# A change to a kernel

A Trainium2 kernel in raw Bass. Each change is traced through the code before it is run; then its result is given, and at the end why.

## The inputs

From the reference program:

~~~python
kernel_name = 'mk_audio_tower_d1_tok_aud1d1024_r4_7cfa3a'
~~~

The reference program's inputs, by name, type and shape:

~~~text
x: float32 [64, 2048]
L0_tok_W_h: float32 [32, 1024]
L0_tok_b_h: float32 [1024]
L0_tok_W_o: float32 [1024, 256]
L0_tok_b_o: float32 [256]
L0_tok_W_r: float32 [32, 256]
L0_tok_b_r: float32 [256]
L0_ffn_wqkv: float32 [2, 256, 1536]
L0_ffn_q_scale: float32 [2, 64]
L0_ffn_k_scale: float32 [2, 64]
L0_ffn_wo: float32 [2, 512, 256]
L0_ffn_ln_g: float32 [2, 256]
L0_ffn_ln_b: float32 [2, 256]
L0_ffn_w1: float32 [2, 256, 1364]
L0_ffn_b1: float32 [2, 1364]
L0_ffn_w2: float32 [2, 682, 256]
L0_ffn_b2: float32 [2, 256]
~~~

## The kernel

This version passes the check below. Parts that the changes do not touch are left out, as marked.

~~~python
from contextlib import ExitStack
import numpy as np
import concourse.bass as bass
from concourse import mybir
F32 = mybir.dt.float32
F32R = mybir.dt.float32r
BF16 = mybir.dt.bfloat16
ALU = mybir.AluOpType
ACT = mybir.ActivationFunctionType
AX_X = mybir.AxisListType.X
P = 128
ROWS, LENGTH = 64, 2048
PATCH = 16
TOKENS = LENGTH // PATCH
D = 256
KD = D // P
MID = 1024
KM = MID // P
IH, IHD = 16, 16
HEADS, HD = 8, 64
INNER = HEADS * HD
KI = INNER // P
HID = int(D * 4 * 2 / 3)
KH = -(-HID // P)
HTAIL = HID - (KH - 1) * P
HPAD = KH * P
BIAS_ROW = 64
DEPTH = 2
GROUP = 4
GROUPS = ROWS // GROUP
GT = GROUP * TOKENS
STACK = 3 * PATCH + 2 * (PATCH + 2)
EPS = 1e-5
MASKED = -1e30
def need(eng, sem, n):
    if not isinstance(n, int) or n > 0:
        eng.wait_ge(sem, n)
# ... lines 38 to 59 left out
        "neg_half": m.sb("neg_half", [P, IH]),
# ... lines 61 to 65 left out
def min_int(n, bound):
    return min(n, bound) if isinstance(n, int) else n
def run_eights(eng, count, depth, body, loop=True):
    head = -(-(depth + 2) // 8) * 8 if loop else count
# ... lines 70 to 80 left out
def front(nc, c, weights, tables, x, W_h, b_h, W_o, b_o, W_r, b_r, h_out, n_out):
    NW = MID + D
    ROWS_W = 2 * PATCH + 2
    W = 2 * IHD
    OUT, STAT, CENT, SCORE, WEIGH, TURN, DONE, STORE = 8, 9, 10, 11, 12, 13, 13, 14
    with ExitStack() as space:
# ... lines 87 to 110 left out
        E = n.sb("E", [P, 2, 4, 512])
# ... lines 112 to 131 left out
        banks = c["banks"]
# ... lines 133 to 137 left out
        ps_h = banks[:, 7, 0:D]
# ... lines 139 to 142 left out
        hid_ps, tanh_done, hid_done, hi_done, lo_done, h_ps, h_done = [m.sem(k) for k in (
            "hid_ps", "tanh_done", "hid_done", "hi_done", "lo_done", "h_ps", "h_done")]
# ... lines 145 to 186 left out
        def front_pool(pool):
# ... lines 188 to 206 left out
            pool.affine_select(out=c["ident_b"][:], in_=c["ident_b"][:], compare_op=ALU.not_equal, fill=1.0,
                               base=0, pattern=[[-1, P]], channel_multiplier=1).then_inc(made, 1)
# ... lines 209 to 229 left out
            def body(t, i, u, on):
# ... lines 231 to 245 left out
                    pool.tensor_tensor(rstd[:, slot:slot + 1], var[:], c["neg_half"][:, 0:1], ALU.pow
                                       ).then_inc(s["rstd"], 1)
# ... lines 248 to 256 left out
                    pool.tensor_tensor(rstd2[:, slot:slot + 1], var2[:], c["neg_half"][:, 0:1], ALU.pow
                                       ).then_inc(s["rstd2"], 1)
# ... lines 259 to 267 left out
        def front_scalar(act):
# ... lines 269 to 275 left out
            def body(t, i, u, on):
# ... lines 277 to 297 left out
                if on(SCORE):
# ... lines 299 to 301 left out
                    act.activation(topT[:], ps_turn[:, 0], ACT.Copy).then_inc(s["mT_ready"], 1)
                if on(4):
                    tanh(t, 0)
                if on(SCORE):
                    for g in range(2):
                        need(act, s["shifted"], b + 1)
                        need(act, s["outT_ps"], b - 1)
                        act.activation(E[:, (u - SCORE) % 2, 2 * g:2 * g + 2], ps_S[:, 2 * g:2 * g + 2], ACT.Exp
                                       ).then_inc(s["exp_done"], 1)
                if on(4):
                    tanh(t, 1)
                if on(WEIGH):
# ... lines 314 to 316 left out
                    act.activation(outT[:], ps_turn, ACT.Copy).then_inc(s["outT_ready"], 1)
            return run_eights(act, ROWS, STORE, body)
        def front_vector(dve):
# ... lines 320 to 334 left out
            def body(t, i, u, on):
                if isinstance(t, int) and t == 2:
                    dve.wait_ge(wo_in, 16)
                    dve.tensor_scalar(wo_hi[:], wo[:], 0.5, None, ALU.mult).then_inc(wo_split, 1)
# ... lines 339 to 384 left out
                if on(STAT):
# ... lines 386 to 388 left out
                    dve.tensor_scalar(v1[:, slot, :, 0:IHD],
                                      h[:, (u - STAT) % 8].rearrange("p (h d) -> p h d", d=IHD), mv[:, slot, 0:1],
                                      rstd[:, slot:slot + 1], ALU.subtract, ALU.mult).then_inc(s["norm"], 1)
# ... lines 392 to 401 left out
        def front_tensor(pe):
            pe.wait_ge(made, 1)
            def hidden(t, i, u, half):
                b, k = 2 * (t - 4) + half, 2 * (u % 4) + half
                if k == 0:
                    need(pe, xT_ready, 2 * i + u // 4)
                if k == 6 and b > 6:
                    need(pe, xT_ready, min_int(2 * i + u // 4 + 1, GROUPS))
                if isinstance(t, int) and b == 0:
                    pe.wait_ge(stacked, 64)
                need(pe, hid_done, b - 1 if b < 2 * GROUP else b)
                pe.matmul(hidden_bank(t, half), w_stack[:, k * P:(k + 1) * P], xT[:, (u // 4 + 1) % 2], start=True, stop=True
                          ).then_inc(hid_ps, 1)
            def row_out(t, i, u, lo, hi):
# ... lines 416 to 424 left out
                for k in range(lo, hi):
# ... lines 426 to 429 left out
                    last = pe.matmul(ps_h, hid_lo[:, slot, k, tok], wo_hi[:, k], start=False, stop=(k == KM - 1))
                if hi == KM:
                    last.then_inc(h_ps, 1)
            def body(t, i, u, on):
                if on(SCORE):
# ... lines 435 to 437 left out
                    for j in range(4):
                        for k in range(4):
                            own = slice(W * k, W * k + W)
                            last = pe.matmul(ps_S[:, k, j * P:(j + 1) * P], cT[own, slot, j], cT[own, slot, j],
                                             start=(j == 0), stop=False, skip_group_check=True)
                    last.then_inc(s["S_ps"], 1)
                if on(TURN):
# ... lines 445 to 447 left out
                    for j in range(4):
                        last = pe.transpose(ps_out[:, 4 * j:4 * j + 4].rearrange("p h d -> p (h d)"), outT[:, j],
                                            c["ident"][:])
                    last.then_inc(s["out_ps"], 1)
                if on(CENT):
# ... lines 453 to 458 left out
                    for j in range(4):
                        last = pe.matmul(ps_turn[:, j], v1[:, slot, 4 * j:4 * j + 4].rearrange("p h d -> p (h d)"),
                                         centre[:], start=True, stop=True)
                    last.then_inc(s["cT_ps"], 1)
                if on(0) and u % 4 == 3:
# ... lines 464 to 468 left out
                    for r in range(GROUP):
                        last = pe.transpose(turned_bank(t)[0:STACK, r * P:(r + 1) * P], x_stack[:, u // 4, r].bitcast(F32),
                                            c["ident"][:])
                    last.then_inc(xT_ps, 1)
# ... lines 473 to 487 left out
                if on(SCORE):
                    b = t - SCORE
                    need(pe, s["mT_ready"], b + 1)
                    for j in range(4):
                        for k in range(4):
                            own = slice(W * k, W * k + W)
                            last = pe.matmul(ps_S[:, k, j * P:(j + 1) * P], sel[own, j], topT[own], start=False,
                                             stop=(j == 3), skip_group_check=True)
                    last.then_inc(s["shifted"], 1)
# ... lines 497 to 500 left out
                if on(WEIGH):
# ... lines 502 to 506 left out
                    for j in range(4):
                        for k in range(4):
                            last = pe.matmul(ps_turn[W * k:W * k + W, j], v1[:, slot, 4 * j + k],
                                             E[:, slot % 2, k, j * P:(j + 1) * P], start=True, stop=True,
                                             skip_group_check=True)
                    last.then_inc(s["outT_ps"], 1)
            return run_eights(pe, ROWS, STORE, body, loop=False)
        done = {"out_rows": h_ps, "rows_read": h_done, "turned": s["out_ps"], "attended": s["att_done"], "stored": stored}
        return [m, n], done, (front_sync, front_pool, front_scalar, front_vector, front_tensor)
FULL = KH - 1
WHOLE = FULL * P
# ... lines 518 to 525 stand in the diff
        if before:
# ... lines 527 to 536 stand in the diff
        self.q_scale, self.k_scale, self.cos, self.sin = q_scale, k_scale, cos, sin
        self.ln_g, self.ln_b, self.b1 = ln_g, ln_b, b1
        self.cos_s = m.sb("cos_s", [P, DEPTH, 2, 1, HD])
        self.sin_s = m.sb("sin_s", [P, DEPTH, 2, 1, HD])
        self.g_col = m.sb("g_col", [P, DEPTH, KD])
        self.b_col = m.sb("b_col", [P, DEPTH, KD])
        self.b1_col = m.sb("b1_col", [P, DEPTH, NB])
# ... lines 544 to 548 left out
    def clear(self, pool):
        pool.memset(self.b1_col[:], 0.0).then_inc(self.cleared, 1)
    def load(self, sp):
        slow = {"allow_slow_non_contiguous": True}
        for layer in range(DEPTH):
            for k, src in enumerate((self.q_scale, self.k_scale)):
                sp.dma_start(self.scales[:, layer, k], src[layer].partition_broadcast(P)).then_inc(self.loaded, 16)
# ... lines 556 to 558 left out
        for layer in range(DEPTH):
# ... lines 560 to 570 left out
    def scale(self, dve):
        half = HD // 2
        dve.wait_ge(self.loaded, 16 * (2 * DEPTH + 2))
        for layer in range(DEPTH):
            scales = self.scales[:, layer]
            dve.tensor_tensor(self.cos_s[:, layer, :, 0], self.cos_t[:], scales, ALU.mult).then_inc(self.made, 1)
            for lo, hi in ((0, half), (half, 0)):
                dve.tensor_tensor(self.sin_s[:, layer, :, 0, lo:lo + half], self.sin_t[:, :, lo:lo + half],
                                  scales[:, :, hi:hi + half], ALU.mult).then_inc(self.made, 1)
class Weights:
    PIECES = KD + 1
    STRIPS = KD * NB + KH * D // P
    def __init__(self, nc, m, wqkv, wo, w1, w2, b2):
# ... lines 584 to 590 left out
        self.a_split, self.f_split = m.sem("a_split"), m.sem("f_split")
# ... lines 592 to 612 left out
    def load_forward(self, pool, layer, piece):
        self.wait_split(pool)
        if piece < KD:
            rows = self.w1[layer, piece * P:(piece + 1) * P]
            self.clear_tail(pool, self.stage[:, TAIL * P:NB * P])
            for a in range(2):
                pool.dma_start(self.stage[:, a * WHOLE:(a + 1) * WHOLE], rows[:, a * HID:a * HID + WHOLE]
                               ).then_inc(self.loaded, 16)
                at = TAIL * P + a * G_AT
                pool.dma_start(self.stage[:, at:at + HTAIL], rows[:, a * HID + WHOLE:(a + 1) * HID]
                               ).then_inc(self.loaded, 16)
        else:
            one = G_AT + HTAIL
            tail = slice(FULL * D, KH * D)
# ... lines 627 to 629 left out
            for at in (0, G_AT):
                pool.dma_start(self.stage[at:at + HTAIL, tail], self.w2[layer, WHOLE:HID]).then_inc(self.loaded, 16)
# ... lines 632 to 634 left out
    def wait_split(self, pool):
        if self.done[0]:
            pool.wait_ge(self.a_split, self.done[0])
        if self.done[1]:
            pool.wait_ge(self.f_split, self.done[1])
# ... lines 640 to 667 left out
    def forward_part(self, pool, layer, step):
        for piece, first, strips in ((0, 3, NB), (1, 17, NB), (KD, 31, KH * D // P)):
            if step == first - 2:
                self.load_forward(pool, layer, piece)
            if first <= step < first + strips:
# ... lines 673 to 682 left out
                pool.tensor_tensor(lo[:, cols], self.stage[:, cols], hi[:, cols].bitcast(F32), ALU.subtract
                                   ).then_inc(self.f_split, 1)
                self.done = (self.done[0], self.strips)
def layers(nc, c, w, tables, first, xa, xb, out, extra):
# ... lines 687 to 689 left out
    cos_s, sin_s, g_col, b_col, b1_col = tables.cos_s, tables.sin_s, tables.g_col, tables.b_col, tables.b1_col
    with ExitStack() as ctx:
        m = Memory(nc, ctx, "attn")
        banks = c["banks"]
        ps_qk = banks[:, 0:2]
        ps_v = banks[:, 2]
# ... lines 696 to 709 left out
        add = n.sb("add", [P, 2, GROUP, D])
# ... lines 711 to 715 left out
        yn = n.sb("xn", [P, GROUP, D])
        yg = n.sb("xg", [P, KD, GT])
        yT_hi = n.sb("xT_hi", [P, 2, KD, GT], F32R)
        yT_lo = n.sb("xT_lo", [P, 2, KD, GT], F32R)
        gate = n.sb("gate", [P, 2, GT])
        gated = n.sb("gated", [P, 2, GT])
# ... lines 722 to 733 left out
        sums = m.sb("sums", [P, 2, HEADS // 2])
        rsum = m.sb("rsum", [P, 2, HEADS // 2])
        oT_hi = m.sb("oT_hi", [P, KI, P], F32R)
        oT_lo = m.sb("oT_lo", [P, KI, P], F32R)
        x_new = m.sb("x_new", [P, 2, D])
# ... lines 739 to 744 stand in the diff
        h_pads, y_pad, y_stored = [n.sem(k) for k in ("h_pads", "x_pad", "stored")]
        f = {k: n.sem(k) for k in (
            "stat", "aggr", "eps_done", "rstd_done", "norm", "xT_ps", "xg", "xT_hi", "xT_lo", "h_ps", "gate_done",
            "gated_done", "h_hi", "h_lo", "out_ps", "x_done", "sum_done")}
        XT_AT = 3
        ORDER = (0, 1, FULL) + tuple(range(2, FULL))
        with ExitStack() as only_attention:
# ... lines 752 to 759 left out
            E = ma.sb("E", [P, 2, HEADS // 2, P])
            ET = ma.sb("ET", [P, 2, HEADS // 2, P])
        with ExitStack() as only_forward:
            mf = Memory(nc, only_forward, "ffn")
            h_hi = mf.sb("h_hi", [P, 2, FULL, GT], F32R)
            h_lo = mf.sb("h_lo", [P, 2, FULL, GT], F32R)
        def rows(ap, t):
# ... lines 767 to 772 stand in the diff
                need(sp, st, 32 * (t + 1))
            local = t - layer * GROUPS
            sp.dma_start(y[1:P, u, :, 0:P], shifted(xb, local)).then_inc(y_ld[u], 16)
            sp.dma_start(y[:, u, :, P:3 * P], rows(xb, local)).then_inc(y_ld[u], 16)
# ... lines 777 to 785 left out
        def attention_sync(sp, layer, before=None):
            L = layer * ROWS
            def body(t, i, u, on):
# ... lines 789 to 805 stand in the diff
            def body(t, i, u, on):
                step = t - G if isinstance(t, int) else None
                if on(0) and step not in (0, 1):
                    load_group(sp, layer, t, i, u)
# ... lines 810 to 812 left out
                if on(2) and layer == LAST:
                    need(sp, f["sum_done"], GROUP * (t - 3))
                    sp.dma_start(add[:, u % 2], rows(extra, t - 2 - G)).then_inc(add_ld[u % 2], 16)
# ... lines 816 to 819 left out
        def group_rstd(pool, t):
            need(pool, f["eps_done"], t + 1)
            need(pool, f["norm"], GROUP * t)
            pool.tensor_tensor(rstd[:], var[:], c["neg_half"][:, 0:GROUP], ALU.pow).then_inc(f["rstd_done"], 1)
        def attention_pool(pool, layer, before=None):
            L = layer * ROWS
            def body(t, i, u, on):
                step = t - L if isinstance(t, int) else None
                if on(1):
# ... lines 829 to 832 left out
                    pool.tensor_tensor(qk[:, slot].rearrange("p a n -> p (a n)"),
                                       rot_a[:].rearrange("p a h d -> p (a h d)"),
                                       rot_b[:].rearrange("p a h d -> p (a h d)"), ALU.add).then_inc(s["roped"], 1)
                    need(pool, s["normed"], 2 * b + 2)
                    need(pool, s["exp_done"], 2 * (b - 1))
                    pool.tensor_tensor(rn[:, slot, HEADS:], ssm[:, HEADS:], c["neg_half"][:, HEADS:], ALU.pow
                                       ).then_inc(s["rn_done"], 1)
# ... lines 840 to 842 left out
                    pool.tensor_tensor(kh, kh, rn[:, slot, HEADS:].unsqueeze(2).to_broadcast([P, HEADS, HD]),
                                       ALU.mult).then_inc(s["qk_done"], 1)
                    pool.tensor_tensor(rn[:, slot, 0:HEADS], ssm[:, 0:HEADS], c["neg_half"][:, 0:HEADS], ALU.pow
                                       ).then_inc(s["rn_done"], 1)
# ... lines 847 to 853 stand in the diff
            G = layer * GROUPS
            def body(t, i, u, on):
                step = t - G if isinstance(t, int) else None
                if on(0) and step != 0:
                    group_rstd(pool, t)
                if layer < LAST and step is not None and step <= w.PIECES:
                    if step == 1:
                        pool.wait_ge(s["out_ps"], (layer + 1) * ROWS)
                    if step:
                        w.split_attention(pool, layer + 1, step - 1)
# ... lines 864 to 879 stand in the diff
                b, slot = t - 3, (u - 3) % 2
                if r == 0:
                    need(act, s["nbias_done"], b + 1)
                    need(act, s["e_ps"], 2 * b)
                for i in range(HEADS // 2):
                    h = 2 * i + r
                    last = act.activation(E[:, r, i], ps_s[:, r, i * P:(i + 1) * P], ACT.Exp,
                                          bias=nbias[:, r, i:i + 1], scale=rn[:, slot, h:h + 1],
                                          accum_out=sums[:, r, i:i + 1])
                last.then_inc(s["exp_done"], 1)
            def body(t, i, u, on):
# ... lines 891 to 898 stand in the diff
                    act.activation(xT_hi[:, u % 2].rearrange("p k n -> p (k n)"), ps_x[:, 0:D], ACT.Copy
                                   ).then_inc(s["xT_hi"], 1)
                if on(3):
                    exps(t, u, 0)
                    exps(t, u, 1)
                if on(1):
# ... lines 905 to 907 left out
                    act.activation(v[:, (u - 1) % 4], ps_v[:], ACT.Copy).then_inc(s["v_done"], 1)
                if on(2):
                    b = t - 2
                    need(act, s["q_ps"], b + 1)
                    need(act, s["s_ps"], b)
# ... lines 913 to 924 stand in the diff
                    for r, src in ((0, ps_q), (1, ps_k)):
# ... lines 926 to 938 stand in the diff
            act.wait_ge(h_pads, 2)
            def body(t, i, u, on):
                step = t - G if isinstance(t, int) else None
                for p, k in enumerate(ORDER):
# ... lines 943 to 958 stand in the diff
                            act.activation(h_hi[:, slot, k], gated[:, p % 2], ACT.Copy).then_inc(f["h_hi"], 1)
                        else:
# ... lines 961 to 966 stand in the diff
            g = GROUP * t
            need(dve, y_ld[u], 32 * (i + 1))
            need(dve, f["norm"], g)
            for r in range(GROUP):
                dve.bn_stats(stats[:, r], y[:, u, r, 0:D]).then_inc(f["stat"], 1)
            need(dve, f["stat"], g + GROUP)
            take_wait(dve, scratch[:])
            for r in range(GROUP):
                dve.bn_aggr(mv[:, r], stats[:, r]).then_inc(f["aggr"], 1)
            need(dve, f["aggr"], g + GROUP)
            dve.tensor_scalar(var[:], mv[:, :, 1], EPS, None, ALU.add).then_inc(f["eps_done"], 1)
        def group_normalise(dve, t, u):
            need(dve, f["rstd_done"], t + 1)
            need(dve, f["xT_ps"], KD * t)
            for r in range(GROUP):
                dve.tensor_scalar(yn[:, r], y[:, u, r, 0:D], mv[:, r, 0:1], rstd[:, r:r + 1],
                                  ALU.subtract, ALU.mult).then_inc(f["norm"], 1)
        def group_low(dve, t, u):
            for kk in range(KD):
# ... lines 986 to 991 stand in the diff
            def normalise(t, r):
                b = t - 3
                need(dve, s["exp_done"], 2 * b + r + 1)
# ... lines 995 to 997 left out
                dve.tensor_tensor(E[:, r], E[:, r], rsum[:, r].unsqueeze(2).to_broadcast([P, HEADS // 2, P]),
                                  ALU.mult).then_inc(s["en_done"], 1)
            def body(t, i, u, on):
# ... lines 1001 to 1015 left out
                if on(1):
                    for lo_, hi_ in ((0, half), (half, 0)):
                        last = dve.tensor_tensor(rot_b[:, :, :, lo_:lo_ + half], ps_qkh[:, :, :, hi_:hi_ + half],
                                                 sin_s[:, layer, :, :, lo_:lo_ + half].to_broadcast(
# ... lines 1020 to 1026 stand in the diff
                    need(dve, res_ld[slot], 16 * (hf + 1))
                    need(dve, stored[slot], 16 * hf)
                    dve.tensor_tensor(x_new[:, slot], ps_x[:, D:2 * D], x_res[:, slot], ALU.add).then_inc(s["x_done"], 1)
                if on(1):
# ... lines 1031 to 1033 left out
                    dve.tensor_reduce(ss[:], sq[:], AX_X, ALU.add).then_inc(s["normed"], 1)
                    need(dve, s["normed"], 2 * b + 1)
                    dve.tensor_tensor(ssm[:], ss[:], tiny[:], ALU.max).then_inc(s["normed"], 1)
                if on(2):
# ... lines 1038 to 1041 left out
                                      negate=True).then_inc(s["top_done"], 1)
                    need(dve, s["top_done"], b + 1)
                    need(dve, s["rn_done"], 2 * b + 2)
# ... lines 1045 to 1072 stand in the diff
                if k < FULL:
                    dve.tensor_tensor(h_lo[:, slot, k], gated[:, p % 2], h_hi[:, slot, k].bitcast(F32),
                                      ALU.subtract).then_inc(f["h_lo"], 1)
                else:
                    dve.tensor_tensor(h_tail[G_AT:G_AT + HTAIL, slot], gated[0:HTAIL, p % 2],
                                      h_tail[0:HTAIL, slot].bitcast(F32), ALU.subtract).then_inc(f["h_lo"], 1)
            def row_done(t, i, u, r):
                j = GROUP * (t - 2) + r
                need(dve, f["out_ps"], j + 1)
                dst = y_new[:, r]
                if r == 0:
                    need(dve, y_stored, 16 * (t - 2))
                if layer < LAST:
                    dve.tensor_tensor(dst, ps_out[r % 2], y[:, (u - 2) % 4, r, P:3 * P], ALU.add).then_inc(f["sum_done"], 1)
                else:
                    if r == 0:
                        need(dve, add_ld[u % 2], 16 * (2 * (i - G // 4) + (u - 2) // 2 + 1))
                    dve.tensor_tensor(dst, ps_out[r % 2], y[:, (u - 2) % 4, r, P:3 * P], ALU.add).then_inc(f["x_done"], 1)
                    need(dve, f["x_done"], j + 1 - LAST * ROWS)
                    dve.tensor_tensor(dst, dst, add[:, u % 2, r], ALU.add).then_inc(f["sum_done"], 1)
            def body(t, i, u, on):
                step = t - G if isinstance(t, int) else None
                for p in range(KH):
# ... lines 1096 to 1102 stand in the diff
                        if p == 0:
                            group_statistics(dve, t, i, u)
                        if p == 1:
                            group_normalise(dve, t, u)
                        if p == XT_AT:
                            group_low(dve, t, u)
                if on(1):
                    low_part(t, u, KH - 1)
            run_from(dve, G, GROUPS, 2, body)
# ... lines 1112 to 1120 stand in the diff
            k, slot, j = ORDER[p], (u - 1) % 2, KH * (t - 1) + p
            need(pe, f["gated_done"], j - 1)
# ... lines 1123 to 1132 stand in the diff
                    last = pe.matmul(dst, w.w1_lo[:, kk, at], yT_hi[:, slot, kk], start=False,
                                     stop=(kk == KD - 1))
            last.then_inc(f["h_ps"], 1)
        def attention_tensor(pe, layer, before=None):
            L = layer * ROWS
            def project(out_, slot, cols):
                for k in range(KD):
                    pe.matmul(out_, xT_hi[:, slot, k], w.w_hi[:, k, cols], start=(k == 0), stop=False)
# ... lines 1141 to 1146 stand in the diff
                    need(pe, x_ld[u % 2], 32 * (2 * i + u // 2 + 1))
                    need(pe, s["xT_lo"], t)
                    need(pe, s["x_done"], t - 5)
                    for k in range(KD):
                        last = pe.transpose(ps_x[:, k * P:(k + 1) * P], x[:, u % 2, k * P:(k + 1) * P], c["ident"][:])
                    last.then_inc(s["xT_ps"], 1)
                if on(1):
# ... lines 1154 to 1161 left out
                    need(pe, s["squared"], b)
                    for j in range(2):
                        last = project(ps_qk[:, j], slot, slice(j * INNER, (j + 1) * INNER))
                    last.then_inc(s["qk_ps"], 1)
# ... lines 1166 to 1174 stand in the diff
                        need(pe, f["sum_done"], layer * ROWS)
                    need(pe, s["qk_done"], b + 1)
                    need(pe, s["et_done"], 2 * (b - 1))
                    for a, dst, turned in ((0, ps_q, "q_ps"), (1, ps_k, "k_ps")):
                        for k in range(KI):
                            last = pe.transpose(dst[:, k * P:(k + 1) * P], qk[:, slot, a, k * P:(k + 1) * P],
                                                c["ident"][:])
                        last.then_inc(s[turned], 1)
                if on(5):
# ... lines 1184 to 1187 left out
                    need(pe, s["x_done"], b)
                    out_ = ps_x[:, D:2 * D]
                    for k in range(KI):
                        pe.matmul(out_, oT_hi[:, k], w.wo_hi[:, k], start=(k == 0), stop=False)
# ... lines 1192 to 1197 stand in the diff
                    for r, dst in ((0, ps_q), (1, ps_k)):
                        need(pe, s["kT_done" if r else "qT_done"], min_int(b + 2, L + ROWS))
                        need(pe, s["en_done"], 2 * b + r + 1)
                        for j in range(HEADS // 2):
                            last = pe.transpose(dst[:, j * P:(j + 1) * P], E[:, r, j], c["ident"][:])
                        last.then_inc(s["e_ps"], 1)
                if on(2):
                    need(pe, s["exp_done"], 2 * (t - 2))
# ... lines 1206 to 1222 stand in the diff
                        pe.wait_ge(done["attended"], ROWS)
                    for r in range(2):
                        own = slice(r * HD, (r + 1) * HD)
# ... lines 1226 to 1230 left out
                    for j in range(HEADS // 2):
                        for r in range(2):
                            part = slice(r * HD, (r + 1) * HD)
                            pe.matmul(ps_s[0:HD, r, j * P:j * P + HD], qT[part, j, 0:HD], kT[part, j, 0:HD],
                                      start=False, stop=True, skip_group_check=True)
# ... lines 1236 to 1244 stand in the diff
            def row_out(t, u, r):
                j = GROUP * (t - 2) + r
                slot, dst = u % 2, ps_out[r % 2]
# ... lines 1248 to 1251 left out
                for k in range(FULL):
                    pe.matmul(dst, h_hi[:, slot, k, tok], w.w2_hi[:, k], start=(k == 0), stop=False)
                    pe.matmul(dst, h_hi[:, slot, k, tok], w.w2_lo[:, k], start=False, stop=False)
                    pe.matmul(dst, h_lo[:, slot, k, tok], w.w2_hi[:, k], start=False, stop=False)
                pe.matmul(dst, h_tail[:, slot, tok], w.w2_hi[:, FULL], start=False, stop=False)
                pe.matmul(dst, h_tail[:, slot, tok], w.w2_lo[:, FULL], start=False, stop=True).then_inc(f["out_ps"], 1)
# ... lines 1258 to 1264 stand in the diff
                    if on(0) and step != 0 and p == XT_AT:
                        group_turn(pe, t)
            run_from(pe, G, GROUPS, 2, body)
        def between(late, steps, also):
            def before(k):
# ... lines 1270 to 1274 left out
        with nc.Block() as block:
            @block.sync
            def _(sp):
# ... lines 1278 to 1289 left out
                sp.wait_ge(y_stored, 16 * GROUPS * DEPTH)
# ... lines 1291 to 1371 left out
def rotary_tables():
# ... lines 1373 to 1377 left out
    base = (half_idx + np.float32(0.4 * HD)) / np.float32(1.4 * HD)
# ... lines 1379 to 1386 left out
def audio_tower(nc, x, W_h, b_h, W_o, b_o, W_r, b_r, wqkv, q_scale, k_scale, wo, ln_g, ln_b, w1, b1, w2, b2,
# ... lines 1388 to 1390 left out
    with ExitStack() as ctx:
# ... lines 1392 to 1394 left out
        for layer in range(DEPTH):
            last = layer == DEPTH - 1
# ... lines 1397 to 1412 left out
~~~

## The check

Each version is built for the chip and then run in the instruction-level simulator with its race detector on. The run must end, and the outputs must be finite and agree with the reference within bounds. A version can fail by a data race, a semaphore race, a deadlock, NaN or inf, wrong values, a read of memory that it has not written, or a refusal by the build. The simulator fills memory that was never written with NaN and refuses most reads of bytes that still belong to an earlier tile.

## Change 1, to the kernel above

~~~diff
--- before.py
+++ after.py
@@ -518,8 +518,9 @@
 TAIL = 2 * FULL
 NB = TAIL + 1
 G_AT = 64
-def run_from(eng, base, count, depth, body, before=None, loop=True):
+def run_from(eng, base, count, depth, body, before=None, loop=True, tail=0):
     head = -(-(depth + 2) // 4) * 4 if loop else count
+    end = count - tail if loop else count
     def peeled(t):
         body(base + t, (base + t) // 4, t % 4, lambda lag: 0 <= t - lag < count)
     for t in range(head):
@@ -527,10 +528,10 @@
             before(t)
         peeled(t)
     if loop:
-        with eng.Fori(head // 4, count // 4) as i:
+        with eng.Fori(head // 4, end // 4) as i:
             for u in range(4):
                 body(4 * i + (base + u), i + base // 4, u, lambda lag: True)
-    for t in range(count, count + depth):
+    for t in range(end, count + depth):
         peeled(t)
 class Tables:
     def __init__(self, nc, m, q_scale, k_scale, cos, sin, ln_g, ln_b, b1):
@@ -739,6 +740,8 @@
         ask = m.sb("ask", [P, 1])
         ps_out = [banks[:, 3, 0:D], banks[:, 4, 0:D]]
         ps_T = banks[:, 5:7]
+        ps_T_first = banks[:, 3:5]
+        h_first = [banks[:, 5], banks[:, 6]]
         ps_h = [[banks[:, 0], banks[:, 1]], [banks[:, 2], banks[:, 7]]]
         y_ld = [n.sem(f"x_ld{k}") for k in range(4)]
         add_ld = [n.sem("add_ld0"), n.sem("add_ld1")]
@@ -767,6 +770,8 @@
             return ap[bass.ds(GROUP * t, GROUP)].rearrange("b n f -> n b f")
         def shifted(ap, t):
             return ap[bass.ds(GROUP * t, GROUP), 0:P - 1, P:D].rearrange("b n f -> n b f")
+        def h_banks(layer, t, p):
+            return h_first if isinstance(t, int) and t == layer * GROUPS + 1 and p == 1 else ps_h[p % 2]
         def load_group(sp, layer, t, i, u):
             need(sp, f["sum_done"], GROUP * (t - 3))
             for st in stored:
@@ -789,17 +794,18 @@
                 step = t - L if isinstance(t, int) else None
                 if on(0) and not (layer and step in (0, 1)):
                     load_row(sp, layer, t, i, u)
-                if step == ROWS and layer == 0:
+                if step == ROWS - 4 and layer == 0:
                     sp.wait_ge(y_pad, 1)
-                if step in (ROWS, ROWS + 1):
-                    load_group(sp, layer, layer * GROUPS + step - ROWS, layer * GROUPS // 4, step - ROWS)
+                if step in (ROWS - 4, ROWS - 3):
+                    g = step - ROWS + 4
+                    load_group(sp, layer, layer * GROUPS + g, layer * GROUPS // 4, g)
                 if on(5):
                     need(sp, s["x_done"], t - 6)
                     sp.dma_start(x_res[:, (u - 5) % 2], xa[t - 5 - L]).then_inc(res_ld[(u - 5) % 2], 16)
                 if on(6):
                     need(sp, s["x_done"], t - 5)
                     sp.dma_start(xb[t - 6 - L], x_new[:, u % 2]).then_inc(stored[u % 2], 16)
-            run_from(sp, L, ROWS, 6, body, before)
+            run_from(sp, L, ROWS, 6, body, before, tail=4)
         def forward_sync(sp, layer):
             G = layer * GROUPS
             y_out = out if layer == LAST else xa
@@ -847,7 +853,7 @@
                 if step == 1:
                     need(pool, f["out_ps"], layer * ROWS)
                 w.forward_part(pool, layer, step)
-                if step == ROWS + 1:
+                if step == ROWS - 1:
                     group_rstd(pool, layer * GROUPS)
             run_from(pool, L, ROWS, 5, body, before, loop=False)
         def forward_pool(pool, layer):
@@ -864,16 +870,34 @@
                     if step < w.PIECES:
                         w.load_attention(pool, layer + 1, step)
             run_from(pool, G, GROUPS, 2, body)
-        def group_high(act, layer, t, u):
+        def group_gains(act, layer, t):
+            src = ps_T if not isinstance(t, int) or t % GROUPS else ps_T_first
             for kk in range(KD):
                 need(act, f["xT_ps"], KD * t + kk + 1)
                 need(act, f["xT_lo"], KD * (t - 1) + kk + 1)
-                act.activation(yg[:, kk], ps_T[:, kk], ACT.Identity, bias=b_col[:, layer, kk:kk + 1],
+                act.activation(yg[:, kk], src[:, kk], ACT.Identity, bias=b_col[:, layer, kk:kk + 1],
                                scale=g_col[:, layer, kk:kk + 1]).then_inc(f["xg"], 1)
+        def group_high(act, layer, t, u):
             for kk in range(KD):
                 need(act, f["xg"], KD * t + kk + 1)
                 need(act, f["h_ps"], KH * (t - 1))
                 act.activation(yT_hi[:, u % 2, kk], yg[:, kk], ACT.Copy).then_inc(f["xT_hi"], 1)
+        def o_high(act, b):
+            need(act, s["o_ps"], b + 1)
+            need(act, s["out_ps"], b)
+            act.activation(oT_hi[:].rearrange("p k n -> p (k n)"), ps_v[:], ACT.Copy).then_inc(s["oT_hi"], 1)
+        def gate_of(act, layer, t, u, p):
+            k, j = ORDER[p], KH * (t - 1) + p
+            need(act, f["h_ps"], j + 1)
+            need(act, f["gated_done"], j - 1)
+            bias, src = b1_col[:, layer], h_banks(layer, t, p)
+            if k < FULL:
+                act.activation(gate[:, p % 2], src[1], ACT.Gelu, bias=bias[:, FULL + k:FULL + k + 1]
+                               ).then_inc(f["gate_done"], 1)
+            else:
+                g_rows = slice(G_AT, G_AT + HTAIL)
+                act.activation(gate[0:HTAIL, p % 2], src[0][g_rows], ACT.Gelu, bias=bias[g_rows, TAIL:NB]
+                               ).then_inc(f["gate_done"], 1)
         def attention_scalar(act, layer, before=None):
             L = layer * ROWS
             def exps(t, u, r):
@@ -891,8 +915,8 @@
                 step = t - L if isinstance(t, int) else None
                 if step == 0 and layer:
                     act.activation(ask[:], c["neg_half"][:, 0:1], ACT.Exp)
-                if step == ROWS + 3:
-                    group_high(act, layer, layer * GROUPS, 0)
+                if step == ROWS + 1:
+                    group_gains(act, layer, layer * GROUPS)
                 if on(0):
                     need(act, s["xT_ps"], t + 1)
                     need(act, s["v_ps"], t - 1)
@@ -913,12 +937,17 @@
                     act.activation(qT[:].rearrange("p k n -> p (k n)"), ps_q[:], ACT.Copy).then_inc(s["qT_done"], 1)
                     need(act, s["k_ps"], b + 1)
                     act.activation(kT[:].rearrange("p k n -> p (k n)"), ps_k[:], ACT.Copy).then_inc(s["kT_done"], 1)
+                if step == ROWS + 1:
+                    group_high(act, layer, layer * GROUPS, 0)
                 if on(1):
                     b = t - 1
                     need(act, s["rot_b"], b + 1)
                     need(act, s["normed"], 2 * b - 1)
                     act.activation(sq[:].rearrange("p h d -> p (h d)"), ps_qk[:].rearrange("p a n -> p (a n)"),
                                    ACT.Square).then_inc(s["squared"], 1)
+                if step == ROWS + 2:
+                    o_high(act, t - 4)
+                    act.activation(ask[:], c["neg_half"][:, 0:1], ACT.Gelu)
                 if on(3):
                     b = t - 3
                     need(act, s["o_ps"], b)
@@ -926,13 +955,10 @@
                         need(act, s["e_ps"], 2 * b + r + 1)
                         act.activation(ET[:, r].rearrange("p i n -> p (i n)"), src[:], ACT.Copy
                                        ).then_inc(s["et_done"], 1)
-                if on(4):
-                    b = t - 4
-                    need(act, s["o_ps"], b + 1)
-                    need(act, s["out_ps"], b)
-                    act.activation(oT_hi[:].rearrange("p k n -> p (k n)"), ps_v[:], ACT.Copy).then_inc(s["oT_hi"], 1)
-                if step == ROWS + 4:
-                    act.activation(ask[:], c["neg_half"][:, 0:1], ACT.Gelu)
+                if step == ROWS + 3:
+                    gate_of(act, layer, layer * GROUPS + 1, 1, 0)
+                if on(4) and step != ROWS + 2:
+                    o_high(act, t - 4)
             run_from(act, L, ROWS, 5, body, before)
         def forward_scalar(act, layer):
             G = layer * GROUPS
@@ -943,16 +969,8 @@
                     if on(1):
                         slot = (u - 1) % 2
                         j = KH * (t - 1) + p
-                        need(act, f["h_ps"], j + 1)
-                        need(act, f["gated_done"], j - 1)
-                        bias = b1_col[:, layer]
-                        if k < FULL:
-                            act.activation(gate[:, p % 2], ps_h[p % 2][1], ACT.Gelu,
-                                           bias=bias[:, FULL + k:FULL + k + 1]).then_inc(f["gate_done"], 1)
-                        else:
-                            g_rows = slice(G_AT, G_AT + HTAIL)
-                            act.activation(gate[0:HTAIL, p % 2], ps_h[p % 2][0][g_rows], ACT.Gelu,
-                                           bias=bias[g_rows, TAIL:NB]).then_inc(f["gate_done"], 1)
+                        if not (step == 1 and p == 0):
+                            gate_of(act, layer, t, u, p)
                         need(act, f["gated_done"], j + 1)
                         need(act, f["out_ps"], GROUP * (t - 2))
                         if k < FULL:
@@ -961,6 +979,7 @@
                             act.activation(h_tail[0:HTAIL, slot], gated[0:HTAIL, p % 2], ACT.Copy
                                            ).then_inc(f["h_hi"], 1)
                     if on(0) and step != 0 and p == XT_AT:
+                        group_gains(act, layer, t)
                         group_high(act, layer, t, u)
             run_from(act, G, GROUPS, 2, body)
         def group_statistics(dve, t, i, u):
@@ -986,6 +1005,14 @@
                 need(dve, f["xT_hi"], KD * t + kk + 1)
                 dve.tensor_tensor(yT_lo[:, u % 2, kk], yg[:, kk], yT_hi[:, u % 2, kk].bitcast(F32),
                                   ALU.subtract).then_inc(f["xT_lo"], 1)
+        def block_of(dve, layer, t, u, p):
+            k, j = ORDER[p], KH * (t - 1) + p
+            need(dve, f["gate_done"], j + 1)
+            need(dve, f["h_lo"], j - 1)
+            r, at = (P, k) if k < FULL else (HTAIL, TAIL)
+            dve.scalar_tensor_tensor(out=gated[0:r, p % 2], in0=h_banks(layer, t, p)[0][0:r],
+                                     scalar=b1_col[0:r, layer, at:at + 1], in1=gate[0:r, p % 2],
+                                     op0=ALU.add, op1=ALU.mult).then_inc(f["gated_done"], 1)
         def attention_vector(dve, layer, before=None):
             L = layer * ROWS
             ps_qkh = ps_qk.rearrange("p a (h d) -> p a h d", d=HD)
@@ -1020,7 +1047,7 @@
                                                      [P, 2, HEADS, half]), ALU.mult)
                     last.then_inc(s["rot_b"], 1)
                 if step == ROWS + 1:
-                    group_statistics(dve, layer * GROUPS, layer * GROUPS // 4, 0)
+                    group_low(dve, layer * GROUPS, 0)
                 if on(5):
                     b, hf, slot = t - 5, 2 * i + (u - 5) // 2, (u - 5) % 2
                     need(dve, s["out_ps"], b + 1)
@@ -1045,28 +1072,22 @@
                     need(dve, s["exp_done"], 2 * b)
                     dve.tensor_tensor(nbias[:], neg_top[:], rn[:, slot, 0:HEADS].rearrange("p (i r) -> p r i", r=2),
                                       ALU.mult).then_inc(s["nbias_done"], 1)
-                if step == ROWS + 2:
-                    group_normalise(dve, layer * GROUPS, 0)
+                if step == ROWS + 3:
+                    block_of(dve, layer, layer * GROUPS + 1, 1, 0)
                 if on(4):
                     b = t - 4
                     need(dve, s["oT_hi"], b + 1)
                     dve.tensor_tensor(oT_lo[:].rearrange("p k n -> p (k n)"), ps_v[:],
                                       oT_hi[:].rearrange("p k n -> p (k n)").bitcast(F32), ALU.subtract
                                       ).then_inc(s["oT_lo"], 1)
-                if step == ROWS + 3:
-                    group_low(dve, layer * GROUPS, 0)
-            run_from(dve, L, ROWS, 5, body, before)
+                if step == ROWS - 2:
+                    group_statistics(dve, layer * GROUPS, layer * GROUPS // 4, 0)
+                if step == ROWS - 1:
+                    group_normalise(dve, layer * GROUPS, 0)
+            run_from(dve, L, ROWS, 5, body, before, tail=4)
         def forward_vector(dve, layer):
             G = layer * GROUPS
             dve.wait_ge(h_pads, 2)
-            def block_of(t, u, p):
-                k, j = ORDER[p], KH * (t - 1) + p
-                need(dve, f["gate_done"], j + 1)
-                need(dve, f["h_lo"], j - 1)
-                r, at = (P, k) if k < FULL else (HTAIL, TAIL)
-                dve.scalar_tensor_tensor(out=gated[0:r, p % 2], in0=ps_h[p % 2][0][0:r],
-                                         scalar=b1_col[0:r, layer, at:at + 1], in1=gate[0:r, p % 2],
-                                         op0=ALU.add, op1=ALU.mult).then_inc(f["gated_done"], 1)
             def low_part(t, u, p):
                 k, slot, j = ORDER[p], (u - 1) % 2, KH * (t - 1) + p
                 need(dve, f["h_hi"], j + 1)
@@ -1096,7 +1117,8 @@
                     if on(2) and 2 <= p < 2 + GROUP:
                         row_done(t, i, u, p - 2)
                     if on(1):
-                        block_of(t, u, p)
+                        if not (step == 1 and p == 0):
+                            block_of(dve, layer, t, u, p)
                         if p:
                             low_part(t, u, p - 1)
                     if on(0) and step != 0:
@@ -1112,9 +1134,10 @@
         def group_turn(pe, t):
             need(pe, f["norm"], GROUP * (t + 1))
             need(pe, f["xg"], KD * t)
+            dst = ps_T if not isinstance(t, int) or t % GROUPS else ps_T_first
             for kk in range(KD):
                 for r in range(GROUP):
-                    last = pe.transpose(ps_T[:, kk, r * P:(r + 1) * P], yn[:, r, (1 - kk) * P:(2 - kk) * P],
+                    last = pe.transpose(dst[:, kk, r * P:(r + 1) * P], yn[:, r, (1 - kk) * P:(2 - kk) * P],
                                         c["ident"][:])
                 last.then_inc(f["xT_ps"], 1)
         def hidden(pe, layer, t, u, p):
@@ -1123,10 +1146,13 @@
             if p == 0:
                 need(pe, f["xT_hi"], KD * t)
                 need(pe, f["xT_lo"], KD * t)
-            if p == 1 and isinstance(t, int) and t == layer * GROUPS + 1:
-                pe.wait_ge(s["x_done"], (layer + 1) * ROWS)
+            if isinstance(t, int) and t == layer * GROUPS + 1:
+                if p == 1:
+                    pe.wait_ge(s["exp_done"], 2 * ROWS * (layer + 1))
+                if p == 3:
+                    pe.wait_ge(s["x_done"], (layer + 1) * ROWS)
             for a, at in ((1, FULL + k), (0, k)) if k < FULL else ((0, TAIL),):
-                dst = ps_h[p % 2][a]
+                dst = h_banks(layer, t, p)[a]
                 for kk in range(KD):
                     pe.matmul(dst, w.w1_hi[:, kk, at], yT_hi[:, slot, kk], start=(kk == 0), stop=False)
                     pe.matmul(dst, w.w1_hi[:, kk, at], yT_lo[:, slot, kk], start=False, stop=False)
@@ -1141,6 +1167,17 @@
                     pe.matmul(out_, xT_hi[:, slot, k], w.w_lo[:, k, cols], start=False, stop=False)
                     last = pe.matmul(out_, xT_lo[:, slot, k], w.w_hi[:, k, cols], start=False, stop=(k == KD - 1))
                 return last
+            def weigh(t, u):
+                b = t - 4
+                need(pe, s["et_done"], 2 * b + 2)
+                need(pe, s["v_done"], min_int(t, L + ROWS))
+                need(pe, s["oT_lo"], b)
+                for j in range(HEADS // 2):
+                    for r in range(2):
+                        h = 2 * j + r
+                        last = pe.matmul(ps_v[r * HD:(r + 1) * HD, j * P:(j + 1) * P],
+                                         v[:, u, h * HD:(h + 1) * HD], ET[:, r, j], start=True, stop=True)
+                last.then_inc(s["o_ps"], 1)
             def body(t, i, u, on):
                 step = t - L if isinstance(t, int) else None
                 if on(0):
@@ -1166,9 +1203,10 @@
                     need(pe, s["v_done"], b)
                     need(pe, s["oT_lo"], b - 3)
                     project(ps_v[:], slot, slice(2 * INNER, 3 * INNER)).then_inc(s["v_ps"], 1)
-                if step == ROWS + 4:
-                    pe.wait_ge(w.f_split, w.STRIPS * (layer + 1))
-                    hidden(pe, layer, layer * GROUPS + 1, 1, 0)
+                if step == ROWS + 1:
+                    pe.wait_ge(s["et_done"], 2 * (t - 2))
+                    group_turn(pe, layer * GROUPS)
+                    pe.wait_ge(f["xg"], KD * (layer * GROUPS + 1))
                 if on(2):
                     b, slot = t - 2, u % 2
                     if step == 2:
@@ -1192,6 +1230,8 @@
                         pe.matmul(out_, oT_hi[:, k], w.wo_lo[:, k], start=False, stop=False)
                         last = pe.matmul(out_, oT_lo[:, k], w.wo_hi[:, k], start=False, stop=(k == KI - 1))
                     last.then_inc(s["out_ps"], 1)
+                if step == ROWS + 2:
+                    weigh(t, u)
                 if on(3):
                     b = t - 3
                     need(pe, s["et_done"], 2 * b)
@@ -1206,17 +1246,8 @@
                     if isinstance(t, int):
                         pe.wait_ge(s["qT_done"], t - 1)
                         pe.wait_ge(s["kT_done"], t - 1)
-                if on(4):
-                    b = t - 4
-                    need(pe, s["et_done"], 2 * b + 2)
-                    need(pe, s["v_done"], min_int(t, L + ROWS))
-                    need(pe, s["oT_lo"], b)
-                    for j in range(HEADS // 2):
-                        for r in range(2):
-                            h = 2 * j + r
-                            last = pe.matmul(ps_v[r * HD:(r + 1) * HD, j * P:(j + 1) * P],
-                                             v[:, u, h * HD:(h + 1) * HD], ET[:, r, j], start=True, stop=True)
-                    last.then_inc(s["o_ps"], 1)
+                if on(4) and step != ROWS + 2:
+                    weigh(t, u)
                 if on(2):
                     b = t - 2
                     if step == 2 and layer == 0:
@@ -1236,9 +1267,12 @@
                             last = pe.matmul(ps_s[HD:P, r, j * P:(j + 1) * P], qT[part, j, HD:P], kT[part, j],
                                              start=False, stop=True, skip_group_check=True)
                     last.then_inc(s["s_ps"], 1)
-                if step == ROWS + 2:
-                    need(pe, s["exp_done"], 2 * (L + ROWS))
-                    group_turn(pe, layer * GROUPS)
+                if step == ROWS + 1:
+                    pe.wait_ge(w.f_split, w.STRIPS * (layer + 1))
+                    pe.wait_ge(s["squared"], L + ROWS)
+                    hidden(pe, layer, layer * GROUPS + 1, 1, 0)
+                if step == ROWS + 3:
+                    hidden(pe, layer, layer * GROUPS + 1, 1, 1)
             run_from(pe, L, ROWS, 5, body, before)
         def forward_tensor(pe, layer):
             G = layer * GROUPS
@@ -1258,7 +1292,7 @@
             def body(t, i, u, on):
                 step = t - G if isinstance(t, int) else None
                 for p in range(KH):
-                    if on(1) and not (step == 1 and p == 0):
+                    if on(1) and not (step == 1 and p < 2):
                         hidden(pe, layer, t, u, p)
                     if on(2) and 1 <= p <= GROUP:
                         row_out(t, u, p - 1)
~~~

### Trace

Step 1. The hunks in order.
- `run_from` gains `tail`. The loop ends at `count - tail` and the rest is peeled.
- New names: `ps_T_first` is banks 3:5, and `h_first` is banks 5 and 6.
- `h_banks` selects `h_first` only for t = layer*GROUPS+1, p = 1.
- Sync: `y_pad` and `load_group` move from steps 64, 65 to 60, 61, with tail=4.
- Pool: `group_rstd` moves from step 65 to 63.
- Scalar: `group_gains` is split from `group_high`, and both run at step 65. `o_high` is factored out and moved earlier at step 66. The Gelu table load moves to step 66. `gate_of` for block 0 runs at step 67, and `forward_scalar` skips it.
- Vector: statistics at step 62, normalise at 63, `group_low` at 65, `block_of` at 67, tail=4.
- `group_turn` targets `ps_T_first` for the first group. `hidden` has new waits at p = 1 and p = 3.
- Tensor: `weigh` is factored out and runs earlier at step 66. `group_turn` is at step 65 with waits on `et_done` and `xg`. `hidden` p=0 is at step 65 and p=1 at step 67. `forward_tensor` skips p < 2.

Step 2. `run_from`. For depth 5, head = ceil(7/4)*4 = 8. With tail=4, end = 60, the loop covers i = 2..14 (t = 8..59), and the peeled steps are 60..68. For depth 6, head is also 8 and the peel runs 60..69. With tail=0 the loop covers 8..63 and peels 64.. onwards. Every step runs exactly once. `peeled(t)` passes `on = lambda lag: 0 <= t - lag < count`, so at step 60 all lags are on, as in the loop. Indices are `(base + t) // 4` and `t % 4`, which equal the loop's `i + base // 4` and u. This hunk is consistent.

Step 3. Early load and statistics. At step 60, `load_group` for g=0 is issued. It reads the first four rows of `xb`, which were stored long before, and its wait on `stored` is a printed line. At step 61, g=1 is loaded with u=1. The vector engine at step 62 waits `y_ld[u]` for 32*(i+1), and with i = layer*GROUPS//4 this matches two DMAs of 16 each. At step 62 the order is `eps_done`. The pool's `group_rstd` at step 63 waits `eps_done` >= t+1, and `group_normalise` at vector step 63 waits `rstd_done`. The pool does not wait on the vector's step 64 in reaching this: its step 63 work needs vector increments from on(1) of step 63, which precede the end of the vector body where normalise sits. No cycle appears here.

Step 4. Is the first group's transpose into banks 3:5 ordered with the users of `ps_q` and `ps_k`? The line `need(pe, s["kT_done" if r else "qT_done"], ...)` before the E transposes, and `for a, dst, turned in ((0, ps_q, "q_ps"), (1, ps_k, "k_ps"))`, show that both tensors carry two kinds of data: the q/k transposes of row t-2 and the E transposes of row t-3. Their bank numbers are in left-out lines. The new code guards the change of user with:
`if step == ROWS + 1: pe.wait_ge(s["et_done"], 2 * (t - 2))`
and this stands before `group_turn` and before `if on(2)`.

Step 5. What does `et_done` count? The only printed increment is in the scalar body under `if on(3)`: `for r, src in ((0, ps_q), (1, ps_k))`, `need(act, s["e_ps"], 2 * b + r + 1)`, the ET copy, then `.then_inc(s["et_done"], 1)`, with b = t - 3. That is two per row, so row b complete means 2b + 2. `weigh` agrees: `need(pe, s["et_done"], 2 * b + 2)` for b = t - 4, a row whose copies belong to the previous step.

Step 6. Numbers for layer 0, step 65: t = 65. The wait asks for 2*63 = 126, so rows 0..62 must all be copied. Row 62 is copied at scalar step 65 (b = 65-3 = 62), which needs `e_ps` >= 125 and 126. Who raises `e_ps` to 125? The PE line `last.then_inc(s["e_ps"], 1)` under `if on(3)` with b = t - 3, so row 62 is transposed at PE step 65. At PE step 64, on(3) handled row 61 and left `e_ps` at 124.

Step 7. Where is on(3) relative to the new wait within PE step 65? The diff order is on(0); on(1); the new `step == ROWS + 1` block; on(2) with the q/k transposes of row 63; on(5); `step == ROWS + 2` weigh; then on(3). The E transposes are therefore issued by the same in-order PE stream after the wait. They also need `qT_done` >= min(b+2, L+ROWS) = 64, and that copy depends on row 63's q transposes in on(2), again after the wait. They cannot have been issued sooner.

Step 8. Could an offset rescue the count? The sibling line in on(2) is `need(pe, s["et_done"], 2 * (b - 1))` with b = t - 2, which is 2*(t - 3) = 124 at step 65. That value is reachable: row 61 was copied after `e_ps` 124. The new wait is two higher. In earlier steps, 2*(t-3) is the greatest value any printed PE wait ahead of on(3) demands. The on(3) line `need(pe, s["et_done"], 2 * b)` is also 124. A front-end or layer offset does not enter, because t and b are both absolute row numbers and layer 0 starts at L = 0. So `et_done` stays at 124 while PE waits for 126.

Step 9. Who else could move? The scalar engine at step 65 first runs `group_gains`, which needs `xT_ps` >= KD*0 + 1 = 1. Only `group_turn` gives that, and it is behind the blocked wait. So the scalar stops there, before its on(3), and the vector and sync engines drain behind it. The cycle is closed on the PE alone: the wait needs `e_ps` increments that the PE issues later.

Step 10. The remaining places, briefly. `hidden` p=0 at step 65 writes banks 0 and 1, guarded by `squared` >= L+ROWS = 64. The vector's rot_b reads precede the Square through `need(act, s["rot_b"], b + 1)`, so that hand-over is ordered. `hidden` p=1 on banks 5 and 6 waits for all 128 `exp_done`. The p=3 block on banks 2 and 7 waits for `x_done` = 64. `block_of` and `gate_of` are skipped once each in the forward phase, matching their single early call. `scalar_tensor_tensor` takes one PSUM input and one SBUF input, which is within the Trainium skill's PSUM page rule of at most one PSUM tensor input.

Step 11. Correction to the emphasis of step 4: whether banks 3:5 are exactly `ps_q` and `ps_k` does not affect the finding, since the blocked wait precedes any write there.

Step 12. Weighing. The wait `2 * (t - 2)` ahead of the E transposes of row t-3 is unsatisfiable on every schedule in layer 0, before any output is stored. No race or bad read was found in the steps leading up to it. The forecast is that the simulator stops with PE waiting on `et_done` for 126 while it holds 124, a deadlock.

Verdict before the run: it deadlocks (chance of passing: 3 in 100).

### Result

The version deadlocked.

~~~text
DeadlockException: Deadlock detected!
simulate(): machine quiescent with 7 timeline(s) still parked — deadlock:
  Core 0: ACT waits for PE, PE waits for ACT.
  The program has branches, so an instruction said to be still to come may never run.
  Core 0: ACT is stuck at I-6083 (Activation, kernel.py:878): ffn_xT_ps (Sem218) is 0 and must be >= 1. PE I-19168 (Matmult, kernel.py:1140) would add 1, but comes 4 instructions after I-19164, where PE is stuck; 31 more instructions would add to it.
  Core 0: PE is stuck at I-19164 (EventSemaphore, just before kernel.py:1140): attn_et_done (Sem198) is 124 and must be >= 126. ACT I-6107 (Activation, kernel.py:956) would add 1, but comes 17 instructions after I-6083, where ACT is stuck; 27 more instructions would add to it.
  Core 0: PL is stuck at I-3962 (EventSemaphore, just before kernel.py:829): ffn_eps_done (Sem215) is 1 and must be >= 2. DVE I-9268 (TensorScalarPtr, kernel.py:996) would add 1, but comes 40 instructions after I-9200, where DVE is stuck; 14 more instructions would add to it.
  Core 0: DVE is stuck at I-9200 (EventSemaphore, just before kernel.py:1023): attn_exp_done (Sem194) is 124 and must be >= 125. ACT I-6091 (Activation, kernel.py:910) would add 1, but comes 6 instructions after I-6083, where ACT is stuck; 27 more instructions would add to it.
  Core 0: SP is stuck at I-471 (DMACopy, kernel.py:807): attn_x_done (Sem203) is 60 and must be >= 61. DVE I-9216 (TensorTensor, kernel.py:1056) would add 1, but comes 9 instructions after I-9200, where DVE is stuck; 19 more instructions would add to it.
~~~

## Trying a fix

Steps 6 to 8 found it: attn_et_done stays at 124 where `2 * (t - 2)` asks 126, and ffn_xT_ps at 0 holds ACT behind it. The repair must count only rows 0 to 61, whose E transposes precede this wait: `2 * (t - 3)`, also at layer 1.

~~~diff
--- before.py
+++ after.py
@@ -1205,5 +1205,5 @@
                     project(ps_v[:], slot, slice(2 * INNER, 3 * INNER)).then_inc(s["v_ps"], 1)
                 if step == ROWS + 1:
-                    pe.wait_ge(s["et_done"], 2 * (t - 2))
+                    pe.wait_ge(s["et_done"], 2 * (t - 3))
                     group_turn(pe, layer * GROUPS)
                     pe.wait_ge(f["xg"], KD * (layer * GROUPS + 1))
~~~

With 124 the wait passes once ACT has copied row 61, the last E transposes issued; `group_turn` then feeds `group_gains`, and the `xg` wait orders row 63's q/k transposes after those reads. Steps 65 to 67 trace without a further cycle. The risk left is a hidden fault: the banks of `ps_q` and `ps_k`, and any wait for `b1_col` before its earlier reads, stand in left-out lines. Passing is likely. Chance of passing: 85 in 100.

The patched version passed the check.

The run confirms the count and the deadlock's end, in the simulator only, since the patched version was not run on a chip. The patch cures the fault: 124 is the newest count complete before PE's step 65 transposes, and nothing of the change is given up. No order is added beyond need if `ps_q` and `ps_k` lie in the banks of `ps_T_first`, which left-out lines decide. The run also covers the left-out banks and `b1_col` waits that the forecast named as a risk. The check asks for no other repair.

## Why change 1 failed

The rule comes from the code: an instruction stream cannot pass a wait whose missing increments depend on instructions behind that wait in the same stream.

Before the change, `group_turn` stood at the end of step `ROWS + 2`, behind that step's E transposes, and wrote `ps_T`.

A chip would hang too: the Trainium skill's "Debugging Trainium Hangs" page names unsatisfiable semaphore waits as a cause. Not run.

The trace in hindsight. The trace's forecast of a deadlock was right. Steps 6 and 7 decided it. Step 9 reaches the parked ACT correctly, but its "The cycle is closed on the PE alone" is too narrow: the missing `et_done` increments are ACT's, and the message names PE and ACT waiting for each other.

Step 4 left the banks of `ps_q` and `ps_k` to left-out lines, and step 11 rightly set that aside.

PL waits for `ffn_eps_done` 2 and finds 1, so the early statistics of the first group had run, as step 3 traced. The patched version's pass bears out, for the simulator, the early hand-overs of step 10.

To carry over. When a wait is added, moved or given a higher count, or work is moved behind it on the same engine, count which step raises the semaphore to the demanded value, and check that no needed increment depends on an instruction issued behind the wait.
